# A change to a kernel

A Trainium2 kernel in raw Bass. Each change is traced through the code before it is run; then its result is given, and at the end why.

## The kernel

This version passes the check below. Parts that the changes do not touch are left out, as marked.

~~~python
from contextlib import ExitStack
import numpy as np
import concourse.bass as bass
from concourse import mybir
F32 = mybir.dt.float32
F32R = mybir.dt.float32r
BF16 = mybir.dt.bfloat16
I32 = mybir.dt.int32
U32 = mybir.dt.uint32
ALU = mybir.AluOpType
ACT = mybir.ActivationFunctionType
AX = mybir.AxisListType
NB = 32
T = 128
D = 128
SK = 77
# ... lines 17 to 20 left out
DEPTH, HL, DL = 2, 8, 64
WINDOW = 64
HID = int(D * 4 * 2 / 3)
HC = [128, 128, HID - 256]
GB = 4
NG = NB // GB
# ... lines 27 to 31 left out
SEG = 2
NBS = NB // SEG
# ... lines 34 to 38 left out
class It:
    def __init__(self, i, phase, n, unroll, part):
        self.i, self.phase, self.n, self.unroll, self.part = i, phase, n, unroll, part
        self.static = type(i) is int
    def b(self, lag):
        if self.static and not 0 <= self.i - lag < self.n:
            return None
        return self.i - lag
    def m(self, lag, size):
        return (self.phase - lag) % size
    def seen(self, lag):
        return not self.static or self.i >= lag
# ... lines 51 to 60 stand in the diff
        assert (end - first) % unroll == 0
        if part > 0 and between is not None:
            between(part - 1)
# ... lines 64 to 73 stand in the diff
    return (n - 1) * k + j
def count(b, j=1, k=1, base=0):
    return (b + base) * k + j
def program(nc, out, x_in, ctx_in, mask_in, wq0_in, wkv0_in, wo0_in, nrm0_in, wg_in, w1e_in, w3e_in, w2e_in,
            l1_in, wqkv_in, qks_in, wol_in, lng_in, w1l_in, b1l_in, w2l_in,
            ident_in, band_in, rot_in, keyi_in, head_in):
    with ExitStack() as ctx:
# ... lines 81 to 83 left out
        room = [first]
        def at(name, shape, dt=F32):
            size = 2 if dt == BF16 else 4
            for n in shape[1:]:
                size *= n
            t = nc.alloc_sbuf_tensor_at(name, shape, dt, offset=room[0])
            room[0] += (size + 31) // 32 * 32
            assert room[0] <= nc.sbuf_usable_end, name
            return t
        R = [ctx.enter_context(nc.psum_tensor(f"slot{i}", [128, 2, 512], F32)) for i in range(4)]
# ... lines 94 to 100 left out
        ident = at("ident", [128, 128])
# ... lines 102 to 116 left out
        steps = at("steps", [128, NBS])
# ... lines 118 to 123 stand in the diff
        r_["ix"] = at("r_ix", [128, 4, 8], U32)
# ... lines 125 to 150 left out
        h_["eq"] = at("h_eq", [128, 2 * NBS, NE])
        h_["sh"] = at("h_sh", [128, 2 * NBS])
# ... lines 153 to 166 stand in the diff
        lng = at("lng", [128, DEPTH, 2])
        b1l = at("b1l", [128, DEPTH, 6])
        rot = at("rot", [128, 2, 2, 64])
        qks = at("qks", [128, DEPTH, 2, 2, 64])
        T1 = at("T1", [128, DEPTH, 2, 64])
        T2 = at("T2", [128, DEPTH, 2, 64])
        attentions = room[0]
# ... lines 174 to 179 stand in the diff
        w13 = [at(f"w13{p}", [128, NE, 2 * INTER], F32R) for p in "hl"]
        w2e = at("w2e", [128, NCH, 128])
        weights_end = room[0]
        room[0] = attentions
        H2 = at("H2", [128, NB, D])
        assert room[0] <= experts
        room[0] = experts
        wqkv = [[at(f"wqkv{l}{p}", [128, 1536], F32R) for p in "hl"] for l in range(DEPTH)]
        w1l = [[at(f"w1l{l}{p}", [128, 2 * HID], F32R) for p in "hl"] for l in range(DEPTH)]
        assert room[0] <= weights_end
        room[0] = weights_end
# ... lines 191 to 218 left out
        room[0] = ctx_end
        c_ = {}
# ... lines 221 to 227 left out
        c_["kl"] = at("c_kl", [128, SK])
        c_["kb"] = [at(f"c_kb{p}", [128, 2, 4, SK], F32R) for p in "hl"]
        c_["vz"] = at("c_vz", [128, 4, 4, 4 * 40])
        c_["nm"] = at("c_nm", [128, 16])
        c_["p"] = at("c_p", [128, 2, 16, SK])
# ... lines 233 to 265 stand in the diff
        made = {}
        def S(name):
            if name not in made:
                made[name] = sem(name)
            return made[name]
        def load(e):
            def laid(dst, src, done):
                names = "abcd"[:len(dst.shape) - 1]
                e.dma_start(dst[:].rearrange(f"p {' '.join(names)} -> p ({' '.join(names)})"), src).then_inc(S(done), 16)
# ... lines 275 to 323 left out
                e.tensor_tensor(lo[:], stage[:, n, 0:w], hi[:].bitcast(F32), ALU.subtract).then_inc(S("split"), 1)
# ... lines 325 to 362 left out
        def passes(e, o, ws, xs):
            e.matmul(o, ws[1], xs[0], start=True, stop=False)
            e.matmul(o, ws[0], xs[1], start=False, stop=False)
            return e.matmul(o, ws[0], xs[0], start=False, stop=True)
# ... lines 367 to 570 left out
        def exponentials(e, t, slot, half, nbank, nk, done, scale=None, head=lambda h: h):
            for k in range(2 * nbank):
                h = 2 * nbank * half + k
                i = e.activation(t["p"][:, h, :], R[slot][:, k // nbank, nk * (k % nbank):nk * (k % nbank) + nk], ACT.Exp,
                                 bias=t["nm"][:, h:h + 1], scale=1.0 if scale is None else scale[:, head(h):head(h) + 1])
# ... lines 576 to 578 left out
            return e.tensor_tensor(p, p, t["rc"][:, h].unsqueeze(2).to_broadcast([128, h.stop - h.start, nk]), ALU.mult)
# ... lines 580 to 582 left out
        def a_vector(e):
# ... lines 584 to 591 left out
                e.tensor_tensor(a["nm"][:, h], a["mx"][:, h], a["rq"][:, it.m(2, 2), h], ALU.mult)\
                    .then_inc(S(("a_nma", "a_nmb")[half]), 1)
            def step(b, n):
                return (b - 3) * 8 + 4 * n
# ... lines 596 to 625 left out
                e.tensor_tensor(w["gt"][:], R[0][:, 0, 192:192 + NE].unsqueeze(2).to_broadcast([128, NE, NBS]),
                                steps[:].unsqueeze(1).to_broadcast([128, NE, NBS]), ALU.is_gt).then_inc(S("r_nr"), 1)
# ... lines 628 to 643 left out
                e.tensor_tensor(w["of"][:], tile[:], w["st"][:], ALU.subtract).then_inc(S("h_"), 1)
                e.wait_ge(S("h_"), 9 * h + 8)
                e.tensor_scalar(w["of"][:], w["of"][:], 128.0, None, ALU.mult).then_inc(S("h_"), 1)
# ... lines 647 to 683 left out
                    e.tensor_copy(a["pT"][0:SK, 8:16, :].rearrange("p (a c) t -> p a (c t)", a=2), R[3][0:SK, :, :])\
# ... lines 685 to 755 left out
                    e.tensor_tensor(rows(X, b4), rows(X, b4), R[0][:, 0:1, 0:128], ALU.add).then_inc(S("ac_add"), 1)
# ... lines 757 to 911 left out
            def body(it):
                b = it.b(0)
                if b is not None:
                    q = it.m(0, 2)
                    e.wait_ge(S("b_T1"), count(b))
                    if past(b - 2):
                        e.wait_ge(S("b_H"), count(b - 2))
                    e.activation(t["xT"][0][:, q, :], bank(q)[:, 0:128], ACT.Copy).then_inc(S("b_xh"), 1)
                b = it.b(1)
                if b is not None:
                    q = it.m(1, 2)
                    e.wait_ge(S("b_H"), count(b))
                    e.activation(t["s"][:, q, :], bank(2 + q)[:, 0:INTER], ACT.Silu).then_inc(S("b_sil"), 1)
                b = it.b(2)
                if b is not None:
                    q = it.m(2, 2)
                    if past(b - 2):
                        e.wait_ge(S("b_Y"), count(b - 2))
                    e.wait_ge(S("b_T2"), count(b))
                    e.activation(t["gT"][:, q, :, :].rearrange("p a b -> p (a b)"), bank(4 + q)[:, 0:256], ACT.Copy).then_inc(S("b_gT"), 1)
# ... lines 932 to 934 left out
            def body(it):
                b = it.b(0)
                if b is not None:
                    q = it.m(0, 2)
                    e.wait_ge(S("b_xh"), count(b))
                    e.tensor_tensor(t["xT"][1][:, q, :], bank(q)[:, 0:128], t["xT"][0][:, q, :].bitcast(F32), ALU.subtract)\
                        .then_inc(S("b_xl"), 1)
                b = it.b(1)
                if b is not None:
                    q = it.m(1, 2)
                    if past(b - 2):
                        e.wait_ge(S("b_T2"), count(b - 2))
                    e.wait_ge(S("b_sil"), count(b))
                    e.tensor_tensor(t["g"][:, q, :], bank(2 + q)[:, INTER:2 * INTER], t["s"][:, q, :], ALU.mult).then_inc(S("b_g"), 1)
                b = it.b(3)
                if b is not None:
                    m = it.m(3, 4)
                    e.wait_ge(S("b_Y"), count(b))
                    if past(b - 4):
                        e.wait_ge(S(f"b_out{m // 2}"), 4 * (b - m))
                    e.tensor_copy(t["y"][:, m, :], bank(6 + m % 2)[:, 0:128]).then_inc(S("b_ye"), 1)
            pipeline(e, SEG * NT, 4, 4, body)
        def b_sync(e):
            t = g_
            read_at = [e.alloc_register(f"read_at{j}") for j in range(4)]
            def body(it):
                b = it.b(0)
                if b is not None:
                    m = it.m(0, 4)
                    if m == 0:
                        e.load(read_at, table["read"][0:1, bass.ds(b, 4)])
                    k = e.snap(read_at[m], min_val=0, max_val=NE * ROOM)
                    if past(b - 4):
                        e.wait_ge(S("b_T1"), count(b - 4))
                    e.dma_start(t["x"][:, m, :], xs[min(it.part, 1)][bass.ds(k, 128), :]).then_inc(S(f"b_x{m}"), 16)
                b = it.b(8)
                if b is not None and it.m(8, 2) == 1:
                    m = it.m(8, 4)
                    e.wait_ge(S("b_ye"), count(b))
                    h = b // NT if it.static else it.part // 2
                    e.dma_start(ys[h][bass.ds((b - 1 - NT * h) * 128, 256), :].rearrange("(k p) d -> p k d", p=128),
                                t["y"][:, m - 1:m + 1, :]).then_inc(S(f"b_out{m // 2}"), 16)
# ... lines 977 to 981 left out
            def between(part):
# ... lines 983 to 995 left out
            e.tensor_tensor(lo[:], stage[:, half, cols], hi[:].bitcast(F32), ALU.subtract).then_inc(S("split"), 1)
        def c_tensor(e):
# ... lines 998 to 1001 left out
            def body(it):
# ... lines 1003 to 1068 left out
                if b is not None:
                    e.wait_ge(S("ac_xn"), count(b, base=NB))
                    e.transpose(R[0][:, 1, 128:256], t["xn"][:, it.m(2, 2), :], ident[:]).then_inc(S("ac_xTp"), 1)
                b = it.b(6)
                if b is not None:
# ... lines 1074 to 1080 stand in the diff
            e.wait_ge(S("b_gT"), LAST + 1)
            e.wait_ge(S("c_const"), 5)
            def body(it):
                b = it.b(5)
                if b is not None:
                    for half in range(2):
                        e.wait_ge(S(("ac_PTa", "ac_PTb")[half]), count(b, base=NB))
                        e.activation(t["pT"][0:SK, 8 * half:8 * half + 8, :].rearrange("p (a c) t -> p a (c t)", a=2),
                                     R[1][0:SK, :, :], ACT.Copy).then_inc(S(("ac_pTa", "ac_pTb")[half]), 1)
# ... lines 1090 to 1095 left out
                if b is not None:
# ... lines 1097 to 1099 left out
                    vz = t["vz"][0:SK, it.m(3, 4), :, :].rearrange("p g (j k) -> p g j k", k=32 + DH1)[:, :, :, 0:DH1]
                    e.activation(vz, R[0][0:SK, 0, 256:384].rearrange("p (g j k) -> p g j k", g=4, k=DH1), ACT.Copy)\
                        .then_inc(S("ac_v"), 1)
                b = it.b(4)
                if b is not None:
                    e.wait_ge(S("ac_mxb"), count(b, base=NB))
# ... lines 1106 to 1117 stand in the diff
                e.tensor_reduce(t["nm"][:, 8 * half:8 * half + 8], s, AX.X, ALU.max, negate=True)\
                    .then_inc(S(("ac_mxa", "ac_mxb")[half]), 1)
            def body(it):
                b = it.b(2)
                if b is not None:
                    e.wait_ge(S("c_rs"), count(b))
                    layernorm(e, X, t["xn"], b, it.m(2, 2)).then_inc(S("ac_xn"), 1)
# ... lines 1125 to 1148 left out
                    e.scalar_tensor_tensor(out=t["qT"][1][:, it.m(3, 2), :], in0=R[0][:, 0, 0:128], scalar=float(DH1) ** -0.5,
                                           in1=t["qT"][0][:, it.m(3, 2), :].bitcast(F32), op0=ALU.mult, op1=ALU.subtract)\
# ... lines 1151 to 1170 left out
                    e.tensor_tensor(t["oT"][:, it.m(5, 2), :], R[0][:, 1, 0:128], t["rcT"][:], ALU.mult).then_inc(S("ac_oTe"), 1)
# ... lines 1172 to 1174 left out
                if b4 is not None:
                    e.tensor_tensor(rows(X, b4), rows(X, b4), R[0][:, 1:2, 256:384], ALU.add).then_inc(S("ac_add"), 1)
                if b4 is not None:
                    e.wait_ge(S("ac_add"), count(b4, base=NB))
# ... lines 1179 to 1181 left out
                if it.static and 0 <= it.i <= 3:
                    split_layers_dve(e, it.i)
                if it.static and it.i in (1, 2):
# ... lines 1185 to 1192 stand in the diff
            def second_half(part):
# ... lines 1194 to 1196 left out
            def body(it):
                b = it.b(0)
                if b is not None:
# ... lines 1200 to 1203 left out
                    e.tensor_copy(c_["gi"][:, m, :], r_["pos"][:, bass.ds(b, 1), :].rearrange("p a b -> p (a b)")).then_inc(S("c_gi"), 1)
# ... lines 1205 to 1214 left out
                if b is not None:
# ... lines 1216 to 1219 left out
                    e.tensor_copy(c_["c"][:, m:m + 1, :], rows(ctx_sb, b)).then_inc(S("ac_ch"), 1)
                b = it.b(6)
# ... lines 1222 to 1270 stand in the diff
                        e.wait_ge(S("d_exp"), it.upto(4, B))
# ... lines 1272 to 1277 left out
                if b is not None:
                    if it.seen(5):
                        e.wait_ge(S("d_div"), nth(it.upto(5, B), 2, 2))
                    e.wait_ge(S("d_exp"), count(b, base=B))
# ... lines 1282 to 1285 left out
                if b is not None:
                    if it.seen(6):
                        e.wait_ge(S("d_oTe"), it.upto(6, B))
                    e.wait_ge(S("d_div"), count(b, 2, 2, base=B))
# ... lines 1290 to 1293 left out
                if b is not None:
# ... lines 1295 to 1297 left out
                    for h in range(HL):
                        o = DL * (h % 2)
                        mm = e.matmul(R[2][:, h % 2, 128 * (h // 2):128 * (h // 2) + 128], t["qT"][o:o + DL, h // 2, :],
# ... lines 1301 to 1317 stand in the diff
                    for c in range(4):
                        mm = e.matmul(R[1][:, 0, 0:128], t["oT"][:, c, :], wol[:, l, c, :], start=(c == 0), stop=(c == 3))
                    mm.then_inc(S("d_wo"), 1)
                b = it.b(4)
                if b is not None:
                    e.wait_ge(S("d_pT"), count(b, base=B))
                    for h in range(HL):
# ... lines 1325 to 1341 stand in the diff
                    e.activation(t["qT"][:].rearrange("p (a c) t -> p a (c t)", a=2), R[2][:], ACT.Copy).then_inc(S("d_qkT"), 1)
# ... lines 1343 to 1349 stand in the diff
                    e.wait_ge(S("d_PT"), count(b, base=B))
                    e.activation(t["pT"][:].rearrange("p (a c) t -> p a (c t)", a=2), R[3][:], ACT.Copy).then_inc(S("d_pT"), 1)
                b = it.b(5)
                if b is not None:
                    e.wait_ge(S("d_OT"), count(b, base=B))
                    e.activation(t["oT"][:].rearrange("p c t -> p (c t)"), R[1][:, 1, :], ACT.Copy).then_inc(S("d_oTe"), 1)
                b = it.b(1)
                if b is not None:
                    e.wait_ge(S("d_zT"), count(b, base=B))
# ... lines 1359 to 1374 stand in the diff
                    o = R[3][:, :, 0:260].rearrange("p a (j k) -> p a j k", k=65)
                    rc = t["rc"][:].rearrange("p (a j) -> p a j", a=2)
                    e.wait_ge(S("d_PV"), count(b, base=B))
                    e.reciprocal(rc, o[:, :, :, 64]).then_inc(S("d_div"), 1)
                    e.wait_ge(S("d_div"), count(b, 1, 2, base=B))
                    e.tensor_tensor(t["on"][:, it.m(5, 2), :].rearrange("p (a j k) -> p a j k", a=2, j=4), o[:, :, :, 0:64],
# ... lines 1381 to 1393 stand in the diff
                    e.tensor_reduce(t["ss"][:, p, :], t["sq"][:].rearrange("p (h d) -> p h d", d=DL), AX.X, ALU.add)\
                        .then_inc(S("d_rot"), 1)
                    e.wait_ge(S("d_rot"), count(b, 1, 3, base=B))
                    if past(it.i - 4):
                        e.wait_ge(S("d_key"), count(it.i - 4, 1, 3, base=B))
                    e.tensor_scalar(t["vv"][:, p, :], t["ss"][:, p, :], 1e-24, None, ALU.max).then_inc(S("d_rot"), 1)
# ... lines 1400 to 1406 left out
                if b is not None:
# ... lines 1408 to 1410 left out
                    e.tensor_reduce(R[0][:, 0, 0:8], R[2][:].rearrange("p a (j k) -> p a j k", k=128), AX.X, ALU.max, negate=True)\
                        .then_inc(S("d_max"), 1)
                    e.wait_ge(S("d_max"), count(b, 1, 2, base=B))
                    e.tensor_tensor(t["nm"][:].rearrange("p (a j) -> p a j", a=2), R[0][:, 0, 0:8].rearrange("p (a j) -> p a j", a=2),
                                    t["r"][:, it.m(3, 2), 0:8].rearrange("p (j a) -> p a j", a=2), ALU.mult).then_inc(S("d_max"), 1)
                b6 = it.b(6)
                if b6 is not None:
# ... lines 1418 to 1420 left out
                    e.bn_stats(st[:, 0, :], rows(H2, b6)).then_inc(S("ac_bn"), 1)
                b = it.b(1)
# ... lines 1423 to 1429 stand in the diff
                    e.wait_ge(S("d_wo"), count(b5, base=B))
# ... lines 1431 to 1440 stand in the diff
                    p = it.m(2, 2)
                    e.wait_ge(S("d_rot"), count(b, 2, 3, base=B))
                    if past(it.i - 4):
                        e.wait_ge(S("d_exp"), count(it.i - 4, base=B))
                    e.tensor_tensor(t["r"][:, p, :], t["vv"][:, p, :], nhalf[:, 0:16], ALU.pow).then_inc(S("d_key"), 1)
                    e.wait_ge(S("d_rot"), count(b, 3, 3, base=B))
                    e.tensor_tensor(t["A"][:, p, :], t["A"][:, p, :], t["B"][:, p, :], ALU.add).then_inc(S("d_key"), 1)
                    e.wait_ge(S("d_key"), count(b, 2, 3, base=B))
                    A = t["A"][:, p, 512:1024].rearrange("p (h d) -> p h d", d=DL)
                    e.tensor_tensor(A, A, t["r"][:, p, 8:16].unsqueeze(2).to_broadcast([128, HL, DL]), ALU.mult)\
                        .then_inc(S("d_key"), 1)
                b = it.b(6)
# ... lines 1453 to 1466 stand in the diff
                    if l == 0:
                        e.wait_ge(S("d_zn"), count(b))
                        apart(e)
                    if it.seen(4):
                        e.wait_ge(S("d_zT"), it.upto(4, B))
                        apart(e)
                    e.dma_start(d["z"][:, m:m + 1, 0:64], Z[:, bass.ds(b, 1), 0:64]).then_inc(S(f"d_z_{m}"), 16)
                    e.dma_start(d["z"][1:128, m:m + 1, 64:128], Z[0:127, bass.ds(b, 1), 64:128]).then_inc(S(f"d_z_{m}"), 16)
                b = it.b(5)
                if b is not None:
                    s = S(f"d_h2_{it.m(5, 4)}")
                    e.wait_ge(S("d_add"), count(b, base=B))
# ... lines 1479 to 1495 stand in the diff
                        if past(b - 1):
# ... lines 1497 to 1558 stand in the diff
                                                mv[:, bass.ds(bj, 1), 0:1].rearrange("p a b -> p (a b)"), rs[:, bass.ds(bj, 1)],
                                                ALU.subtract, ALU.mult)
                        i.then_inc(S("f_xn"), 1)
                    b = it.b(2)
# ... lines 1563 to 1569 stand in the diff
                            if not (it.static and it.i < 4):
                                e.wait_ge(S(f"out{m}"), 8 * (b - m))
                            e.tensor_tensor(t["o"][:, m, :].rearrange("p (a b) -> p a b", b=128), zr, X[:, bass.ds(b * GB, GB), :],
                                            ALU.add).then_inc(S("f_o"), 1)
                    b = it.b(0)
# ... lines 1575 to 1581 stand in the diff
                        m = it.m(0, 2)
# ... lines 1583 to 1589 stand in the diff
                if b is not None:
                    m = it.m(2, 2)
                    e.wait_ge(S("f_o"), count(b))
                    e.dma_start(out[:, bass.ds(b * 512, 512)], f["o"][:, m, :]).then_inc(S(f"out{m}"), 16)
            pipeline(e, NG, 4, 2, body)
            for m in range(2):
                e.wait_ge(S(f"out{m}"), 16 * NG // 2)
# ... lines 1597 to 1606 left out
        def _(act):
# ... lines 1608 to 1642 stand in the diff
    a["x"] = x.transpose(1, 0, 2).reshape(T, NB * D)
# ... lines 1644 to 1655 left out
    qk = np.stack([i["L1_ffn_q_scale"], i["L1_ffn_k_scale"]], axis=1)
# ... lines 1657 to 1664 left out
        for half in range(2):
# ... lines 1666 to 1671 left out
def constants():
# ... lines 1673 to 1676 left out
    half = np.arange(0, DL, 2, dtype=np.float32)
    freqs = (t.astype(np.float32)[:, None] * (1.0 / np.float32(10000.0) ** (half / DL)).astype(np.float32)[None]).astype(np.float64)
    base = (half + 0.4 * DL) / (1.4 * DL)
    scale = base[None, :].astype(np.float64) ** ((t - T // 2) / float(WINDOW // 2))[:, None]
    cos, sin = np.cos(freqs), np.sin(freqs)
    both = lambda x, y: np.concatenate([x, y], axis=-1)
# ... lines 1683 to 1702 left out
~~~

## The check

Each version is built for the chip and then run in the instruction-level simulator with its race detector on. The run must end, and the outputs must be finite and agree with the reference within bounds. A version can fail by a data race, a semaphore race, a deadlock, NaN or inf, wrong values, a read of memory that it has not written, or a refusal by the build. The simulator fills memory that was never written with NaN and refuses most reads of bytes that still belong to an earlier tile. The race detector takes semaphore waits and drains, with what follows from them, as order. Queue order serves between TensorE's matmuls and transposes, except in the row-tile case below; on another engine it does not order a compute instruction's write after an earlier compute instruction's read, whatever the distance. It also counts as data races, when nothing orders them, two engines on one PSUM bank and 32-partition quadrant, reads included; two matmuls from different row tiles of one tiling mode into one bank and quadrant; and two Pool instructions in which different Q7 cores both read or both write the same 16 partitions, the cores being counted from each operand's start partition. A wait on an engine's compute instruction covers its earlier compute instructions. Most reads of SBUF or PSUM bytes last written under another tensor's name are refused, padding included.

## Change 1, to the kernel above

~~~diff
--- before.py
+++ after.py
@@ -51,10 +51,10 @@
     def upto(self, lag, base=0):
         last = min(self.i - lag, self.n - 1) if self.static else self.i - lag
         return last + base + 1
-def pipeline(eng, n, lags, unroll, body, parts=None, between=None):
+def pipeline(eng, n, lags, unroll, body, parts=None, between=None, first_step=0, last_step=None):
     assert lags % unroll == 0 and (n - lags) % unroll == 0
     ends = (parts or []) + [n]
-    for i in range(lags):
+    for i in range(first_step, lags):
         body(It(i, i % unroll, n, unroll, 0))
     for part, end in enumerate(ends):
         first = lags if part == 0 else ends[part - 1]
@@ -64,10 +64,12 @@
         with eng.Fori(first, end - unroll + 1, unroll) as r:
             for u in range(unroll):
                 body(It(r + u, u, n, unroll, part))
-    for i in range(n, n + lags):
+    for i in range(n, n + lags if last_step is None else last_step):
         body(It(i, i % unroll, n, unroll, len(ends) - 1))
     if between is not None:
         between(len(ends) - 1)
+def step(n, unroll, body, i, *of):
+    body(It(i, i % unroll, n, unroll, 0 if i < n else 1), *of)
 def past(b):
     return type(b) is not int or b >= 0
 def nth(n, j, k):
@@ -118,6 +120,7 @@
         order = at("order", [128, NE, NE])
         tile = at("tile", [128, NT])
         r_ = {}
+        scattered = room[0]
         r_["xn"] = at("r_xn", [128, 2 * GB, 128])
         r_["xT"] = at("r_xT", [128, 128])
         r_["mx"] = at("r_mx", [128, 4, 8])
@@ -153,14 +156,17 @@
         for n in ("expert", "read"):
             table[n] = at("t_" + n, [128, SEG * NT], I32)
         g_ = {}
+        routed_tiles = room[0]
         g_["x"] = at("b_x", [128, 4, 128])
         g_["xT"] = [at(f"b_xT{p}", [128, 2, 128], F32R) for p in "hl"]
         g_["s"] = at("b_s", [128, 2, 256])
         g_["g"] = at("b_g", [128, 2, 256])
         g_["gT"] = at("b_gT", [128, 2, 2, 128])
         g_["y"] = at("b_y", [128, 4, 128])
+        assert room[0] - routed_tiles >= 12288
         nrm0 = at("nrm0", [128, 2])
         st = at("st", [128, ST, 6])
+        staging = room[0]
         stage = at("stage", [128, 2, 2048])
         wol = at("wol", [128, DEPTH, 4, 128])
         w2l = at("w2l", [128, DEPTH, 3, 128])
@@ -174,6 +180,7 @@
         wq0 = [at(f"wq0{p}", [128, H0 * DH0], F32R) for p in "hl"]
         wkv0 = [at(f"wkv0{p}", [128, 512], F32R) for p in "hl"]
         wo0 = at("wo0", [128, 8, 128])
+        fourth = room[0]
         l1 = at("l1", [128, 4, 128])
         wg = at("wg", [128, NE])
         experts = room[0]
@@ -233,33 +240,44 @@
         c_["rcT"] = at("c_rcT", [128, 128])
         c_["pT"] = at("c_pT", [128, 16, 128])
         c_["oT"] = at("c_oT", [128, 2, 128])
+        late = room[0]
         room[0] = weights_end
         Z = at("Z", [128, NB, D])
         d = {}
-        d["v1"] = at("d_v1", [128, 4, HL, 65])
+        after_start = room[0]
+        d["p"] = at("d_p", [128, 2, 8, 128])
+        d["pT"] = at("d_pT", [128, 8, 128])
+        d["qT"] = at("d_qT", [128, 8, 128])
+        d["on"] = at("d_on", [128, 2, 512])
+        d["oT"] = at("d_oT", [128, 4, 128])
+        d["nm"] = at("d_nm", [128, 8])
+        d["rc"] = at("d_rc", [128, 8])
+        assert room[0] <= late
+        room[0] = late
         d["hT"] = [at(f"d_hT{p}", [128, 2, 128], F32R) for p in "hl"]
         d["z"] = at("d_zx", [128, 4, 128])
-        both = room[0]
-        d["sq"] = at("d_sq", [128, 1024])
         d["ss"] = at("d_ss", [128, 2, 16])
         d["vv"] = at("d_vv", [128, 2, 16])
         d["r"] = at("d_r", [128, 2, 16])
+        d["v1"] = at("d_v1", [128, 4, HL, 65])
+        squares = room[0]
+        d["sq"] = at("d_sq", [128, 1024])
+        room[0] = staging
         d["A"] = at("d_A", [128, 2, 1024])
         d["B"] = at("d_B", [128, 2, 1024])
-        d["qT"] = at("d_qT", [128, 8, 128])
-        d["nm"] = at("d_nm", [128, 8])
-        d["p"] = at("d_p", [128, 2, 8, 128])
-        d["pT"] = at("d_pT", [128, 8, 128])
-        d["rc"] = at("d_rc", [128, 8])
-        d["on"] = at("d_on", [128, 2, 512])
-        d["oT"] = at("d_oT", [128, 4, 128])
-        room[0] = both
         f = {}
+        room[0] = staging
+        f["gt"] = at("f_gt", [128, 2, 3, 512])
+        room[0] = scattered
         f["xn"] = at("f_xn", [128, GB, 128])
+        room[0] = routed_tiles
         f["hn"] = at("f_hn", [128, 2, 512])
         f["hs"] = [at(f"f_h{p}", [128, 2, 512], F32R) for p in "hl"]
-        f["gl"] = at("f_gl", [128, 3, 512])
-        f["gt"] = at("f_gt", [128, 2, 3, 512])
+        room[0] = squares
+        f["gl"] = [at(f"f_gl{c}", [128, 512]) for c in range(2)]
+        room[0] = fourth
+        f["gl"].append(at("f_gl2", [128, 512]))
+        room[0] = after_start
         f["o"] = at("f_o", [128, 2, 512])
         xs = [nc.dram_tensor(f"routed{h}", (ZROWS, D), F32, kind="Internal").ap() for h in range(SEG)]
         ys = [nc.dram_tensor(f"answers{h}", (YROWS, D), F32, kind="Internal").ap() for h in range(SEG)]
@@ -1074,7 +1092,7 @@
                     e.wait_ge(S("ac_oTe"), count(b, base=NB))
                     e.matmul(R[0][:, 1, 256:384], t["oT"][:, it.m(6, 2), :], l1[:, 3, :], start=True, stop=True)\
                         .then_inc(S("ac_wo"), 1)
-            pipeline(e, NB, 8, 4, body)
+            return body
         def c_scalar(e):
             t = c_
             e.wait_ge(S("b_ye"), LAST + 1)
@@ -1106,12 +1124,11 @@
                     exponentials(e, p, 3, 1, 4, SK, S("ac_expb"))
                 if it.static and 0 <= it.i <= 3:
                     split_layers_act(e, it.i)
-            pipeline(e, NB, 8, 4, body)
+            return body
         def c_vector(e):
             t = c_
             e.wait_ge(S("b_Y"), LAST + 1)
             e.wait_ge(S("r_w"), 11)
-            e.memset(t["vz"][:], 0.0).then_inc(S("c_const"), 1)
             def largest(b, half, slot):
                 s = R[slot][:, :, 0:4 * SK].rearrange("p a (j k) -> p a j k", k=SK)
                 e.wait_ge(S(("ac_Sa", "ac_Sb")[half]), count(b, base=NB))
@@ -1185,8 +1202,13 @@
                     l = it.i - 1
                     e.tensor_tensor(T1[:, l, :, :], rot[:, 0, :, :], qks[:, l, 0, :, :], ALU.mult).then_inc(S("d_con"), 1)
                     e.tensor_tensor(T2[:, l, :, :], rot[:, 1, :, :], qks[:, l, 1, :, :], ALU.mult).then_inc(S("d_con"), 1)
-            pipeline(e, NB, 8, 4, body)
+            return body
         def c_pool(e):
+            e.wait_ge(S("ac_add"), count(NB - 1))
+            e.memset(c_["vz"][:], 0.0).then_inc(S("c_const"), 1)
+            e.memset(d["v1"][:], 1.0).then_inc(S("d_con"), 1)
+            e.memset(d["z"][0:1, :, 64:128], 0.0).then_inc(S("d_con"), 1)
+            e.memset(H2[0:1, :, 64:128], 0.0).then_inc(S("d_con"), 1)
             e.wait_ge(S("r_w"), 8)
             for m in range(2):
                 e.wait_ge(S(f"b_out{m}"), 16 * NT // 4)
@@ -1222,49 +1244,64 @@
                 if b is not None:
                     e.wait_ge(S("ac_ve"), count(b, base=NB))
                     root(e, b).then_inc(S("ac_rs"), 1)
-            pipeline(e, NB, 8, 4, body, [NBS], second_half)
+            return body, [NBS], second_half
         def load_d(e):
             e.wait_ge(S("b_Y"), LAST + 1)
             e.dma_start(stage[:, 0, 0:1536], wqkv_in[:, 0:1536]).then_inc(S("stage0_in"), 16)
             e.dma_start(stage[:, 1, 0:1536], wqkv_in[:, 1536:3072]).then_inc(S("stage1_in"), 16)
             e.wait_ge(S("split"), 5)
             e.dma_start(stage[:, 0, 0:4 * HID], w1l_in).then_inc(S("stage0_in"), 16)
-        def d_start(e):
-            e.memset(H2[0:1, :, 64:128], 0.0).then_inc(S("d_con"), 1)
-            e.memset(d["v1"][:], 1.0).then_inc(S("d_con"), 1)
-            e.memset(d["z"][0:1, :, 64:128], 0.0).then_inc(S("d_con"), 1)
-            e.wait_ge(S("d_con"), 7)
-        def da_start(e, l):
+        def first_batch(it, lag, upto=0):
+            return it.static and 0 <= it.i - lag <= upto
+        def qk_slot(it):
+            return R[2] if first_batch(it, 2) else R[0]
+        def v_bank(it):
+            return R[3][:, 1, :] if first_batch(it, 2) else R[1][:, 0, :]
+        def z_bank(it):
+            if first_batch(it, 1, 1):
+                return R[2 + it.i - 1][:, 0, 128:256]
+            return R[1][:, 0, 128:256]
+        def slot_free(e, l, n):
             if l == 0:
-                e.wait_ge(S("ac_add"), count(NB - 1, base=NB))
-                e.wait_ge(S("ac_rs"), count(NB - 1, base=NB))
+                if n == 0:
+                    e.wait_ge(S("ac_add"), count(NB - 1, base=NB))
+                    e.wait_ge(S("c_sp"), count(NB - 1, 3, 3))
+                else:
+                    e.wait_ge(S(("ac_pTb", "ac_expa", "ac_expb")[n - 1]), count(NB - 1, base=NB))
             else:
-                e.wait_ge(S("f_add"), count(NG - 1))
-                e.wait_ge(S("f_lo"), count(NG - 1))
+                if n == 0:
+                    e.wait_ge(S("f_add"), count(NG - 1))
+                    e.wait_ge(S("f_hn"), count(NG - 1))
+                else:
+                    e.wait_ge(S("f_gt"), count(NG - 1, (3, 1, 2)[n - 1], 3))
         def da_tensor(e, l):
             t, B = d, NB * l
-            da_start(e, l)
-            e.wait_ge(S("split"), 8)
-            e.wait_ge(S("d_con"), 7)
             def body(it):
+                if it.static and it.i == 0 and l == 0:
+                    e.wait_ge(S("split"), 8)
+                    e.wait_ge(S("d_con"), 7)
                 b = it.b(2)
                 if b is not None:
                     x = [x[:, it.m(2, 2), :] for x in t["hT"]]
-                    if past(b - 1):
+                    if first_batch(it, 3):
+                        slot_free(e, l, 0)
+                        slot_free(e, l, 1)
+                    elif past(b - 1):
                         e.wait_ge(S("d_rot"), count(b - 1, 3, 3, base=B))
-                    if past(b - 1):
                         e.wait_ge(S("d_sq"), count(b - 1, base=B))
                     if it.seen(4):
                         e.wait_ge(S("d_max"), nth(it.upto(4, B), 2, 2))
                     e.wait_ge(S("d_hl"), count(b, base=B))
                     for h in range(2):
-                        mm = passes(e, R[0][:, h, :], x, [w[:, 512 * h:512 * h + 512] for w in wqkv[l]])
+                        mm = passes(e, qk_slot(it)[:, h, :], x, [w[:, 512 * h:512 * h + 512] for w in wqkv[l]])
                     mm.then_inc(S("d_qkp"), 1)
+                    if first_batch(it, 2):
+                        slot_free(e, l, 3)
                     if it.seen(2):
                         e.wait_ge(S("d_hl"), it.upto(2, B))
                     if it.seen(6):
                         e.wait_ge(S("d_add"), it.upto(6, B))
-                    passes(e, R[1][:, 0, :], x, [w[:, 1024:1536] for w in wqkv[l]]).then_inc(S("d_vp"), 1)
+                    passes(e, v_bank(it), x, [w[:, 1024:1536] for w in wqkv[l]]).then_inc(S("d_vp"), 1)
                 b = it.b(3)
                 if b is not None:
                     if it.seen(4):
@@ -1301,17 +1338,19 @@
                                       t["qT"][o:o + DL, 4 + h // 2, :], start=False, stop=(h >= HL - 2))
                     mm.then_inc(S("d_S"), 1)
                 if it.b(5) is not None or it.b(1) is not None:
-                    if it.seen(2):
+                    if it.seen(3):
                         e.wait_ge(S("d_v"), it.upto(2, B))
                     if it.static:
-                        if it.seen(2):
+                        if it.seen(3):
                             e.wait_ge(S("d_hl"), it.upto(2, B))
                         if it.seen(6):
                             e.wait_ge(S("d_add"), it.upto(6, B))
                 b = it.b(1)
                 if b is not None:
                     e.wait_ge(S(f"d_z_{it.m(1, 4)}"), 8 * (b + B) + 32 - 8 * it.m(1, 4))
-                    e.transpose(R[1][:, 0, 128:256], t["z"][:, it.m(1, 4), :], ident[:]).then_inc(S("d_zT"), 1)
+                    if first_batch(it, 1, 1):
+                        slot_free(e, l, 2 + it.i - 1)
+                    e.transpose(z_bank(it), t["z"][:, it.m(1, 4), :], ident[:]).then_inc(S("d_zT"), 1)
                 b = it.b(5)
                 if b is not None:
                     e.wait_ge(S("d_oTe"), count(b, base=B))
@@ -1325,17 +1364,18 @@
                         mm = e.matmul(R[3][:, h // 4, 65 * (h % 4):65 * (h % 4) + 65], t["pT"][:, 4 * (h % 2) + h // 2, :],
                                       t["v1"][:, it.m(4, 4), h, :], start=True, stop=True)
                     mm.then_inc(S("d_PV"), 1)
-            pipeline(e, NB, 8, 4, body)
+            return body
         def da_scalar(e, l):
             t, B = d, NB * l
-            da_start(e, l)
             def body(it):
                 b = it.b(2)
                 if b is not None:
                     e.wait_ge(S("d_qkp"), count(b, base=B))
                     if past(b - 1):
                         e.wait_ge(S("d_rot"), count(b - 1, 1, 3, base=B))
-                    e.activation(t["sq"][:].rearrange("p (a b) -> p a b", a=2), R[0][:], ACT.Square).then_inc(S("d_sq"), 1)
+                    elif l > 0:
+                        e.wait_ge(S("f_gt"), count(NG - 1, 2, 3))
+                    e.activation(t["sq"][:].rearrange("p (a b) -> p a b", a=2), qk_slot(it)[:], ACT.Square).then_inc(S("d_sq"), 1)
                 b = it.b(3)
                 if b is not None:
                     e.wait_ge(S("d_qkTp"), count(b, base=B))
@@ -1343,7 +1383,7 @@
                 b = it.b(2)
                 if b is not None:
                     e.wait_ge(S("d_vp"), count(b, base=B))
-                    e.activation(t["v1"][:, it.m(2, 4), :, 0:DL], R[1][:, 0, :].rearrange("p (a b) -> p a b", b=DL), ACT.Copy)\
+                    e.activation(t["v1"][:, it.m(2, 4), :, 0:DL], v_bank(it).rearrange("p (a b) -> p a b", b=DL), ACT.Copy)\
                         .then_inc(S("d_v"), 1)
                 b = it.b(4)
                 if b is not None:
@@ -1359,16 +1399,15 @@
                     if it.b(5) is not None:
                         e.wait_ge(S("d_wo"), count(it.b(5), base=B))
                     m = it.m(1, 2)
-                    e.activation(t["hT"][0][:, m, :], R[1][:, 0, 128:256], ACT.Copy).then_inc(S("d_hh"), 1)
+                    e.activation(t["hT"][0][:, m, :], z_bank(it), ACT.Copy).then_inc(S("d_hh"), 1)
                 b = it.b(3)
                 if b is not None:
                     e.wait_ge(S("d_max"), count(b, 2, 2, base=B))
                     exponentials(e, {"p": t["p"][:, it.m(3, 2), :, :], "nm": t["nm"]}, 2, 0, 4, 128, S("d_exp"),
                                  t["r"][:, it.m(3, 2), :], lambda k: 2 * (k % 4) + k // 4)
-            pipeline(e, NB, 8, 4, body)
+            return body
         def da_vector(e, l):
             t, B = d, NB * l
-            da_start(e, l)
             def body(it):
                 b = it.b(5)
                 if b is not None:
@@ -1381,13 +1420,17 @@
                                     rc.unsqueeze(3).to_broadcast([128, 2, 4, 64]), ALU.mult).then_inc(S("d_div"), 1)
                 b = it.b(0)
                 if b is not None and l == 0:
+                    if first_batch(it, 0):
+                        e.wait_ge(S("ac_ch"), count(NB - 1, base=NB))
+                    if it.static:
+                        e.wait_ge(S("ac_rs"), count(b if b < 7 else NB - 1, base=NB))
                     e.tensor_scalar(rows(Z, b), rows(X, b), mv[:, bass.ds(b, 1), 0:1].rearrange("p a b -> p (a b)"),
                                     rs[:, bass.ds(b, 1)], ALU.subtract, ALU.mult).then_inc(S("d_zn"), 1)
                 b = it.b(2)
                 if b is not None:
                     p = it.m(2, 2)
                     e.wait_ge(S("d_qkp"), count(b, base=B))
-                    qk = R[0][:].rearrange("p a (h d) -> p a h d", d=DL)
+                    qk = qk_slot(it)[:].rearrange("p a (h d) -> p a h d", d=DL)
                     A = t["A"][:, p, :].rearrange("p (a h d) -> p a h d", a=2, d=DL)
                     Bt = t["B"][:, p, :].rearrange("p (a h d) -> p a h d", a=2, d=DL)
                     e.wait_ge(S("d_sq"), count(b, base=B))
@@ -1423,7 +1466,7 @@
                 if b is not None:
                     e.wait_ge(S("d_hh"), count(b, base=B))
                     m = it.m(1, 2)
-                    e.tensor_tensor(t["hT"][1][:, m, :], R[1][:, 0, 128:256], t["hT"][0][:, m, :].bitcast(F32), ALU.subtract)\
+                    e.tensor_tensor(t["hT"][1][:, m, :], z_bank(it), t["hT"][0][:, m, :].bitcast(F32), ALU.subtract)\
                         .then_inc(S("d_hl"), 1)
                 b5 = it.b(5)
                 if b5 is not None:
@@ -1431,10 +1474,9 @@
                     e.tensor_tensor(rows(Z, b5), rows(Z, b5), R[1][:, 0:1, 0:128], ALU.add).then_inc(S("d_add"), 1)
                 if b6 is not None:
                     stats_tail(e, b6, S("ac_bn"), S("ac_ag"), S("ac_ve"), base=B + 2 * NB)
-            pipeline(e, NB, 8, 4, body)
+            return body
         def da_pool(e, l):
             t, B = d, NB * l
-            da_start(e, l)
             def body(it):
                 b = it.b(2)
                 if b is not None:
@@ -1453,14 +1495,14 @@
                 if b is not None:
                     e.wait_ge(S("ac_ve"), count(b, base=B + 2 * NB))
                     root(e, b).then_inc(S("ac_rs"), 1)
-            pipeline(e, NB, 8, 4, body)
+            return body
         def da_sync(e, l):
             B = NB * l
             if l == 0:
                 e.wait_ge(S("d_con"), 7)
-            else:
-                e.wait_ge(S("f_add"), count(NG - 1))
             def body(it):
+                if it.static and l > 0 and it.i in (0, 4, 5):
+                    e.wait_ge(S("f_add"), count((0, 1, NG - 1)[(0, 4, 5).index(it.i)]))
                 b = it.b(0)
                 if b is not None:
                     m = it.m(0, 4)
@@ -1479,17 +1521,23 @@
                     e.dma_start(H2[:, bass.ds(b, 1), 0:64], Z[:, bass.ds(b, 1), 0:64]).then_inc(s, 16)
                     e.dma_start(H2[1:128, bass.ds(b, 1), 64:128], Z[0:127, bass.ds(b, 1), 64:128]).then_inc(s, 16)
             pipeline(e, NB, 8, 4, body)
-        def df_start(e, l):
-            e.wait_ge(S("ac_rs"), count(NB - 1, base=NB * l + 2 * NB))
-            e.wait_ge(S("d_hl"), count(NB - 1, base=NB * l))
+        def hidden(c):
+            return R[(2, 3, 1)[c]]
         def df_tensor(e, l):
             t, B = f, NG * l
-            df_start(e, l)
-            e.wait_ge(S("d_add"), count(NB - 1, base=NB * l))
-            e.wait_ge(S("f_con"), l + 1)
-            def body(it):
-                for c, n in enumerate(HC):
+            last = NB * l + NB - 1
+            def body(it, parts=range(3), turn=0):
+                for c in parts:
+                    n = HC[c]
                     b = it.b(1)
+                    if first_batch(it, 1):
+                        if c == 0:
+                            e.wait_ge(S("d_exp"), count(last))
+                        elif c == 1:
+                            e.wait_ge(S("d_div"), count(last, 2, 2))
+                        else:
+                            e.wait_ge(S("d_oTe"), count(last))
+                            e.wait_ge(S("d_add"), count(last))
                     if b is not None:
                         x = [x[:, it.m(1, 2), :] for x in t["hs"]]
                         e.wait_ge(S("f_lo"), count(b, base=B))
@@ -1497,62 +1545,72 @@
                             e.wait_ge(S("f_gt"), count(b - 1, c + 1, 3, base=B))
                         for half in (1, 0):
                             o = half * HID + 128 * c
-                            passes(e, R[1 + c][0:n, half, :], [w[:, o:o + n] for w in w1l[l]], x)\
+                            passes(e, hidden(c)[0:n, half, :], [w[:, o:o + n] for w in w1l[l]], x)\
                                 .then_inc(S("f_g" if half else "f_a"), 1)
                     b = it.b(2)
                     if b is not None and c == 0:
                         if past(b - 1):
                             e.wait_ge(S("f_add"), count(b - 1, base=B))
+                        if first_batch(it, 2):
+                            e.wait_ge(S("d_max"), count(last, 2, 2))
+                            e.wait_ge(S("f_con"), l + 1)
                         e.wait_ge(S("f_gt"), count(b, 3, 3, base=B))
                         for j in range(GB):
                             for k in range(3):
                                 n = 128 if k < 2 else HC[2] + 1
-                                mm = e.matmul(R[0][:, 1, 128 * j:128 * j + 128],
+                                mm = e.matmul(R[0][:, 0, 128 * j:128 * j + 128],
                                               t["gt"][0:n, it.m(2, 2), k, 128 * j:128 * j + 128],
                                               w2l[0:n, l, k, :], start=(k == 0), stop=(k == 2))
                         mm.then_inc(S("f_y"), 1)
                     b = it.b(0)
-                    if b is not None and c == 0:
+                    if b is not None and c == turn:
                         if past(b - 1):
                             e.wait_ge(S("f_hn"), count(b - 1, base=B))
+                        if first_batch(it, 0):
+                            e.wait_ge(S("d_rot"), count(last, 3, 3))
+                            e.wait_ge(S("d_sq"), count(last))
                         e.wait_ge(S("f_xn"), count(b, base=B))
                         for j in range(GB):
-                            mm = e.transpose(R[0][:, 0, 128 * j:128 * j + 128], t["xn"][:, j, :], ident[:])
+                            mm = e.transpose(R[0][:, 1, 128 * j:128 * j + 128], t["xn"][:, j, :], ident[:])
                         mm.then_inc(S("f_xT"), 1)
-            pipeline(e, NG, 4, 2, body)
+            return body
         def df_scalar(e, l):
             t, B = f, NG * l
-            df_start(e, l)
-            def body(it):
-                for c, n in enumerate(HC):
+            def body(it, parts=range(3)):
+                for c in parts:
+                    n = HC[c]
                     b = it.b(1)
                     if b is not None:
                         e.wait_ge(S("f_g"), count(b, c + 1, 3, base=B))
                         if past(b - 1):
                             e.wait_ge(S("f_gt"), count(b - 1, c + 1, 3, base=B))
-                        e.activation(t["gl"][0:n, c, :], R[1 + c][0:n, 1, :], ACT.Gelu, bias=b1l[0:n, l, 3 + c:4 + c])\
+                        e.activation(t["gl"][c][0:n, :], hidden(c)[0:n, 1, :], ACT.Gelu, bias=b1l[0:n, l, 3 + c:4 + c])\
                             .then_inc(S("f_gl"), 1)
                     b = it.b(0)
                     if b is not None and c == 1:
                         e.wait_ge(S("f_hn"), count(b, base=B))
                         e.activation(t["hs"][0][:, it.m(0, 2), :], t["hn"][:, it.m(0, 2), :], ACT.Copy).then_inc(S("f_hi"), 1)
-            pipeline(e, NG, 4, 2, body)
+            return body
         def df_vector(e, l):
             t, B = f, NG * l
-            df_start(e, l)
-            e.memset(t["gt"][:], 1.0).then_inc(S("f_con"), 1)
-            e.wait_ge(S("f_con"), l + 1)
-            def body(it):
-                for c, n in enumerate(HC):
+            def body(it, parts=range(3)):
+                if it.static and it.i == 1 and 0 in parts:
+                    e.memset(t["gt"][64:96, :, 2, :], 1.0).then_inc(S("f_con"), 1)
+                    e.wait_ge(S("f_con"), l + 1)
+                for c in parts:
+                    n = HC[c]
                     b = it.b(1)
                     if b is not None:
                         e.wait_ge(S("f_a"), count(b, c + 1, 3, base=B))
                         e.wait_ge(S("f_gl"), count(b, c + 1, 3, base=B))
-                        e.scalar_tensor_tensor(out=t["gt"][0:n, it.m(1, 2), c, :], in0=R[1 + c][0:n, 0, :],
-                                               scalar=b1l[0:n, l, c:c + 1], in1=t["gl"][0:n, c, :], op0=ALU.add, op1=ALU.mult)\
+                        e.scalar_tensor_tensor(out=t["gt"][0:n, it.m(1, 2), c, :], in0=hidden(c)[0:n, 0, :],
+                                               scalar=b1l[0:n, l, c:c + 1], in1=t["gl"][c][0:n, :], op0=ALU.add, op1=ALU.mult)\
                             .then_inc(S("f_gt"), 1)
                     b = it.b(0)
                     if b is not None and c == 0:
+                        if it.static:
+                            done = b * GB + GB - 1 if b < 3 else NB - 1
+                            e.wait_ge(S("ac_rs"), count(done, base=NB * l + 2 * NB))
                         for j in range(GB):
                             bj = b * GB + j
                             i = e.tensor_scalar(t["xn"][:, j:j + 1, :], rows(H2, bj),
@@ -1563,7 +1621,7 @@
                     if b is not None and c == 0:
                         zr = Z[:, bass.ds(b * GB, GB), :]
                         e.wait_ge(S("f_y"), count(b, base=B))
-                        e.tensor_tensor(zr, zr, R[0][:, 1, :].rearrange("p (a b) -> p a b", b=128), ALU.add).then_inc(S("f_add"), 1)
+                        e.tensor_tensor(zr, zr, R[0][:, 0, :].rearrange("p (a b) -> p a b", b=128), ALU.add).then_inc(S("f_add"), 1)
                         if l == DEPTH - 1:
                             m = it.m(2, 2)
                             e.wait_ge(S("f_add"), count(b, base=B))
@@ -1575,7 +1633,7 @@
                     if b is not None and c == 0:
                         m = it.m(0, 2)
                         e.wait_ge(S("f_xT"), count(b, base=B))
-                        e.tensor_scalar(t["hn"][:, m, :], R[0][:, 0, :], lng[:, l, 0:1], lng[:, l, 1:2], ALU.mult, ALU.add)\
+                        e.tensor_scalar(t["hn"][:, m, :], R[0][:, 1, :], lng[:, l, 0:1], lng[:, l, 1:2], ALU.mult, ALU.add)\
                             .then_inc(S("f_hn"), 1)
                     b = it.b(0)
                     if b is not None and c == 1:
@@ -1583,7 +1641,41 @@
                         e.wait_ge(S("f_hi"), count(b, base=B))
                         e.tensor_tensor(t["hs"][1][:, m, :], t["hn"][:, m, :], t["hs"][0][:, m, :].bitcast(F32), ALU.subtract)\
                             .then_inc(S("f_lo"), 1)
-            pipeline(e, NG, 4, 2, body)
+            return body
+        def c_into_d(e, c, d, parts=None, between=None):
+            pipeline(e, NB, 8, 4, c, parts, between, last_step=NB + 4)
+            step(NB, 4, d, 0)
+            step(NB, 4, d, 1)
+            step(NB, 4, c, NB + 4)
+            step(NB, 4, d, 2)
+            step(NB, 4, c, NB + 5)
+            step(NB, 4, c, NB + 6)
+        def d_into_f(e, d, f, split=False):
+            pipeline(e, NB, 8, 4, d, first_step=3, last_step=NB + 2)
+            step(NG, 2, f, 0)
+            step(NB, 4, d, NB + 2)
+            step(NB, 4, d, NB + 3)
+            if split:
+                step(NG, 2, f, 1, [0], 1)
+                step(NB, 4, d, NB + 4)
+                step(NG, 2, f, 1, [1, 2], 1)
+            else:
+                step(NB, 4, d, NB + 4)
+                step(NG, 2, f, 1)
+            step(NB, 4, d, NB + 5)
+            step(NB, 4, d, NB + 6)
+        def f_into_d(e, f, d):
+            pipeline(e, NG, 4, 2, f, first_step=2, last_step=NG + 1)
+            step(NB, 4, d, 0)
+            step(NB, 4, d, 1)
+            step(NG, 2, f, NG + 1)
+            step(NB, 4, d, 2)
+        def from_c_on(e, c, d, f, parts=None, between=None, split=False):
+            c_into_d(e, c, d[0], parts, between)
+            d_into_f(e, d[0], f[0], split)
+            f_into_d(e, f[0], d[1])
+            d_into_f(e, d[1], f[1], split)
+            pipeline(e, NG, 4, 2, f[1], first_step=2)
         def df_sync(e):
             def body(it):
                 b = it.b(2)
@@ -1608,35 +1700,27 @@
             split_act(act)
             a_scalar(act)
             b_scalar(act)
-            c_scalar(act)
-            for l in range(DEPTH):
-                da_scalar(act, l)
-                df_scalar(act, l)
+            from_c_on(act, c_scalar(act), [da_scalar(act, l) for l in range(DEPTH)], [df_scalar(act, l) for l in range(DEPTH)])
         @block.vector
         def _(dve):
             split_dve(dve)
             a_vector(dve)
             b_vector(dve)
-            c_vector(dve)
-            d_start(dve)
-            for l in range(DEPTH):
-                da_vector(dve, l)
-                df_vector(dve, l)
+            from_c_on(dve, c_vector(dve), [da_vector(dve, l) for l in range(DEPTH)], [df_vector(dve, l) for l in range(DEPTH)])
         @block.gpsimd
         def _(pool):
             start_pool(pool)
             a_pool(pool)
-            c_pool(pool)
-            for l in range(DEPTH):
-                da_pool(pool, l)
+            steps_of_c, halves, second_half = c_pool(pool)
+            steps_of_d = [da_pool(pool, l) for l in range(DEPTH)]
+            c_into_d(pool, steps_of_c, steps_of_d[0], halves, second_half)
+            pipeline(pool, NB, 8, 4, steps_of_d[0], first_step=3)
+            pipeline(pool, NB, 8, 4, steps_of_d[1])
         @block.tensor
         def _(pe):
             a_tensor(pe)
             b_tensor(pe)
-            c_tensor(pe)
-            for l in range(DEPTH):
-                da_tensor(pe, l)
-                df_tensor(pe, l)
+            from_c_on(pe, c_tensor(pe), [da_tensor(pe, l) for l in range(DEPTH)], [df_tensor(pe, l) for l in range(DEPTH)], split=True)
 def lay_out(i):
     x = i["x"]
     a = {}
~~~

### Trace

1. Hunks in order.
 - `pipeline` gains `first_step` and `last_step`; `step` runs one static trip.
 - Layout: `f_xn` over `r_xn`; `f_hn`, `f_hh`, `f_hl` over the `b_` tiles; `d_A`, `d_B`, `f_gt` over `stage`; `f_gl` split over `d_sq` and `l1`; `d_p` to `d_rc` over the `c_` tiles; `hT`, `z`, `ss`, `vv`, `r`, `v1`, `sq` at `late`; `f_o` over `d_p`.
 - The `vz`, `v1`, `z` and `H2` memsets move to Pool.
 - `qk_slot`, `v_bank`, `z_bank` choose R[2]/R[3] for the first batches; `slot_free` replaces `da_start`.
 - `hidden` gives R[2], R[3], R[1]; R[0]'s two banks swap roles in f; the `gt` memset shrinks.
 - `df_start` is replaced by per-batch waits; c, d and f steps are interleaved.

2. Are all trips run once? c runs to 35, then 36, 37, 38, with d 0, 1, 2 between. Printed c work has lag 6 at most, so block 31 ends at trip 37. d resumes at 3, runs to 33, then 34 to 38; its lag 6 ends at 37. f runs 0, 1, then 2 to 8, then 9; lag 2 with NG=8 ends at 9. The last f runs from 2 to 11. Phases are `i % unroll`, as before. Nothing printed is dropped.

3. Sizes. HID = 341 and HC[2] = 85. The `b_` tiles are six times 2048 = 12288 bytes; `hn` plus two `hs` are 3*4096 = 12288. `stage` is 16384, A plus B 16384, `f_gt` 12288. `d_sq` is 4096, two `gl` tiles 4096. `f_xn` takes 2048 of 4096. `f_gl2` and `l1` are both 2048, and `H2` is already asserted to lie below `experts`. Does `H2` cover `fourth`? `wkv0` is 4096 and `wo0` 4096; the eight output chunks of `wo0` suggest a 1024-wide `wq0` at 8192, giving exactly 16384. The value of H0*DH0 is left out, so this rests on shapes.

4. Space at `late`: the tail adds 2048+2048+384+8320+4096 = 16896 bytes. Some c tiles are left out, so the total cannot be formed; `at` asserts it.

5. Pool memsets. They wait for phase a's last `ac_add`. `d_con` gets 4 from Vector (T1, T2 twice) and 3 from Pool: 7. `vz` is written by ScalarE only after `c_const` 5. Vector lost its `d_con` wait; are its reads of T1 ordered after its own writes? PE waits `S("d_con"), 7` at d trip 0, and Vector waits `d_qkp` at trip 2, so the order follows.

6. Z over the context bytes. Vector at d trip 0 waits `ac_ch` for block 31, then `ac_rs` for block b; trip 7 waits for all 32, which covers the rolled trips. Pool and Vector both place c 36 before d 2, so the root of block 30 gets its `ac_ve`. No cycle.

7. PSUM, c into d, layer 0.
 - Trip 1: z goes to R[2] bank 0 after `ac_expa` of block 31, ScalarE trip 35, before d 0.
 - Trip 2: qk of block 0 goes to R[2], after `d_hl` 1, whose producer follows `d_hh`. v goes to R[3] bank 1 after `ac_expb`; z of block 1 goes to R[3] bank 0.
 - Is the dropped `d_v` wait at trip 2 needed? v is in bank 1 and z in bank 0, so these are different banks.
 - Trip 3: qk goes to R[0] after `ac_add` and `c_sp`, v to R[1] after `ac_pTb`; `seen(3)` then waits `d_v` 2 before z enters R[1].
 - Block 0's q/k transposes into R[2] follow Vector's rotation and ScalarE's square, through `d_rot` and `d_key`. The wait opening that block is left out.

8. The SBUF side of the same join. `qT` is first written at trip 3, on ScalarE behind `d_qkTp`, which PE issues after c 37. `A` and `B` are written after `d_qkp`, which follows `split` 8. Stage readers are thus finished.

9. d into f. PE f 0 waits `d_rot` and `d_sq` of block 31, both made at trip 33, then writes R[0] bank 1. Vector's max goes to bank 0 at trip 34. f 1: R[2] waits `d_exp` (trip 34); R[3] waits `d_div`; R[1] waits `d_oTe` and `d_add`, trip 36. Could PE stall ahead of them? The split puts only c=0 before d 36, while `[1, 2]` follow it; the other engines have d 36 before f 1. With `turn` 1, the transposes of f batch 1 come after the c=1 passes, none of which waits for Vector's f 1. No cycle.

10. The smaller memset: `t["gt"][64:96, :, 2, :]` covers rows 64 to 95 of both slots. The tail matmul reads rows 0 to 85; rows 0 to 84 come from `scalar_tensor_tensor`, row 85 from the memset. It runs in both layers at trip 1, `f_con` reaches l+1, and Vector has waited for `d_PV` of block 31, which lies after PE's reads of A.

11. H2 and statistics. Batches 0, 1, 2 wait `ac_rs` for blocks 3, 7, 11; batch 3 waits for 31. `f_add` of batch 0 rewrites Z blocks 0 to 3, whose H2 copies have completed through the statistics chain. Vector's d trip 37 precedes f 3, so this wait is reachable.

12. f into d, layer 1. Sync waits one batch at trip 0, two at trip 4, eight at trip 5, where H2 copies begin. Z blocks 0 to 3, then 4, are therefore final when loaded. R[2] and R[3] wait `f_gt` parts 1 and 2 of batch 7; R[1] waits part 3, R[0] `f_add` and `f_hn`. `sq` is rewritten after `f_gt` part 2, covering reads of both `gl` tiles there. `A` follows Vector's wait on `f_y` at f 9. Pool's `r` write follows `d_rot`, hence `d_qkp`, hence PE's wait on `d_exp`. `v1`'s ones and `z`'s zeros are overlaid by nothing.

13. `f_o` over `d_p`: only layer 1 writes it, at f trip 2, after Vector's `d_div` wait implies PE finished reading `d_p`.

14. Weighing: no printed line leaves a failure. The riskiest access is the first qk write into R[2] at d trip 2, closed by `slot_free(e, l, 2 + it.i - 1)` and the `d_hl` wait. What remains is unseen layout and left-out waits. The forecast is a pass.

Verdict before the run: it passes the check (chance of passing: 77 in 100).

### Result

The version passed the check. It also gave the right result on a Trainium2 chip.

## Why change 1 passed

A near version deadlocked:

~~~text
DeadlockException: Deadlock detected!
simulate(): machine quiescent with 20 timeline(s) still parked — deadlock:
  core 0 I-15445: parked on SemWait { wait: SyncWait { sync_type: semaphore, id: 243, ant_name: Some("f_xn"), wait_mode: sem_ge_imm, wait_value: Some(2), wait_reg: None }, receive_overhead_ns: 29 }
  core 0 I-2506: parked on SemWait { wait: SyncWait { sync_type: semaphore, id: 187, ant_name: Some("d_OT"), wait_mode: sem_ge_imm, wait_value: Some(32), wait_reg: None }, receive_overhead_ns: 8 }
[cut]
~~~

From that version to this one:

~~~diff
--- before.py
+++ after.py
@@ -1527,5 +1527,5 @@
             t, B = f, NG * l
             last = NB * l + NB - 1
-            def body(it, parts=range(3)):
+            def body(it, parts=range(3), turn=0):
                 for c in parts:
                     n = HC[c]
@@ -1564,5 +1564,5 @@
                         mm.then_inc(S("f_y"), 1)
                     b = it.b(0)
-                    if b is not None and c == 0:
+                    if b is not None and c == turn:
                         if past(b - 1):
                             e.wait_ge(S("f_hn"), count(b - 1, base=B))
@@ -1657,7 +1657,7 @@
             step(NB, 4, d, NB + 3)
             if split:
-                step(NG, 2, f, 1, [0])
+                step(NG, 2, f, 1, [0], 1)
                 step(NB, 4, d, NB + 4)
-                step(NG, 2, f, 1, [1, 2])
+                step(NG, 2, f, 1, [1, 2], 1)
             else:
                 step(NB, 4, d, NB + 4)
~~~

The easiest break is in `d_into_f` with `split=True`. TensorE issues `step(NG, 2, f, 1, [0], 1)` before `step(NB, 4, d, NB + 4)`, so nothing in the early part may need work that other engines do after their own trip 36.

In the near version the transposes ran under `c == 0`, inside the early part. They waited for `f_xn` 2, which is `count(1)`. Vector makes that increment in f trip 1, after its d trip 36. There `b5` is 31, and Vector needs `d_wo` 32, which TensorE issues in its own trip 36, behind the `f_xn` wait. The message fits: one timeline parked on `f_xn` 2, another on `d_OT` 32. The second is ScalarE's wait at lag 5 in trip 36, for TensorE's output of block 31.

`c == turn` with `turn` 1 moves the transposes behind trip 36. The early c=0 passes wait only for `f_lo` 1, made in f trip 0, and `d_exp` 32, made at trip 34. Up to `f_xn` 2, the printed waits of Vector's c=0 work in f trip 1 are on those passes, ScalarE's `f_gl`, its own `f_con` and Pool's `ac_rs` for block 7, and none of them needs TensorE's moved transposes, so Vector reaches `f_xn` 2. Its wait for `f_xT` 2 comes only after that. The rule, that an in-order queue must not wait for what its own later instructions enable, comes from the code and the message.

The trace in hindsight. The forecast was right. Step 9 decided it: only c=0 goes before d 36, and `turn` 1 puts the transposes after the c=1 passes. It did not name the `f_xn` 2 wait that the near version hit. Recounted: `f_xn` 2 is `count(1)`, `d_OT` 32 is `count(31)`, and the tail at `late` is 16896 bytes. Step 3 inferred H0*DH0, step 4 could not form the total, and steps 2, 6 and 7 lean partly on left-out lines. The pass settles that the build finds room and that the run ends, with a right result on the chip too.

To carry over. When a software pipeline's drain is interleaved with the next one's start and one engine gets a different step order, list each wait in the piece moved early, and check that its producer does not sit behind a step on another engine that needs this engine's later step.
